# A change to a kernel

A Trainium2 kernel in raw Bass. Each change is traced through the code before it is run; then its result is given, and at the end why.

## The inputs

From the reference program:

~~~python
kernel_name = 'mk_lm_tower_d1_tok_ids2048_r4_105da2'
~~~

The reference program's inputs, by name, type and shape:

~~~text
x: int32 [16, 512]
L0_tok_emb_table: float32 [50257, 128]
L0_tok_conv_w: float32 [128, 128, 3]
L0_tok_conv_b: float32 [128]
L0_tok_spos0: float32 [128, 128]
L0_tok_spos1: float32 [128, 128]
L0_attn_Wq: float32 [512, 512]
L0_attn_bq: float32 [512]
L0_attn_Wk: float32 [512, 512]
L0_attn_bk: float32 [512]
L0_attn_Wv: float32 [512, 512]
L0_attn_bv: float32 [512]
L0_attn_Wout: float32 [512, 512]
L0_attn_bout: float32 [512]
L0_ffn_ln_gamma: float32 [512]
L0_ffn_ln_beta: float32 [512]
L0_ffn_spline_bases: float32 [64, 8, 16]
L0_ffn_spline_slopes: float32 [64, 8, 16]
L0_ffn_output_scale: float32 [64]
~~~

## The kernel

This version passes the check below. Parts that the changes do not touch are left out, as marked.

~~~python
from contextlib import ExitStack
import numpy as np
import concourse.bass as bass
from concourse import mybir
F32 = mybir.dt.float32
F32R = mybir.dt.float32r
BF16 = mybir.dt.bfloat16
I32 = mybir.dt.int32
ALU = mybir.AluOpType
ACT = mybir.ActivationFunctionType
X_AXIS = mybir.AxisListType.X
P = 128
B = 16
T = 512
C = 128
R = 4
H, DH = 16, 32
G = 4
HG = H // G
KT = T // P
SLOTS = G * KT
NT = 64
DS = 8
CL = 8
GRID = 16
LN_EPS = 1e-5
BIG = 1e30
# ... lines 28 to 83 stand in the diff
LN2_STEPS = 19
# ... lines 85 to 91 stand in the diff
    for b in range(B - 2, B + 1):
        batch(b)
def present(n):
    return not isinstance(n, int) or 0 <= n < B
def wait(eng, sem, value):
    if isinstance(value, int) and value <= 0:
        return
    eng.wait_ge(sem, value)
def apart(eng, carrier):
    eng.sem_inc(carrier, 1)
def build(nc, io):
    with ExitStack() as ctx:
        def sb(name, shape, dt=F32):
            return ctx.enter_context(nc.sbuf_tensor(name, shape, dt))
        def ps(name, shape):
            return ctx.enter_context(nc.psum_tensor(name, shape, F32))
        def sem(name):
            return ctx.enter_context(nc.semaphore(name))
# ... lines 110 to 114 left out
        wo = sb("wo", [P, KT, T])
# ... lines 116 to 118 left out
        attn_t = sb("attn_t", [P, KT, T])
        back_h = sb("back_h", [P, R, T])
        h_emb = sb("h_emb", [P, 2 + T])
        h_rest = sb("h_rest", [P, R - 1, T])
        qk_part = [sb(f"qk_{p}", [P, 2, T], F32R) for p in ("hi", "lo")]
        recip = sb("recip", [P, T])
        emb = sb("emb", [P, KT, C])
        sel = sb("sel", [P, KT, C])
        sel_t = sb("sel_t", [P, T])
        posenc = sb("posenc", [P, KT, C])
        xf = sb("xf", [P, 2, T])
        sign = sb("sign", [P, 2, T], BF16)
# ... lines 131 to 137 stand in the diff
        spos = sb("spos", [P, 2, C])
        ident = sb("ident", [P, P])
        ones = sb("ones", [P, P])
        bqk = sb("bqk", [P, 2, G])
        token_ids = sb("token_ids", [P, KT], I32)
        sel_stat = sb("sel_stat", [P, 4, KT])
        row_max = sb("row_max", [P, HG * KT])
        shift = sb("shift", [P, 2 * HG * KT], F32R)
        shift_t = sb("shift_t", [2 * HG * KT, P], F32R)
# ... lines 147 to 160 left out
        key = sb("key", [P, NT])
# ... lines 162 to 178 left out
        tile_sign = sb("tile_sign", [NT, DS])
        def onehots(n):
            return xf[:, n % 2, 0:R * NT].rearrange("p (r t) -> p r t", t=NT)
        def onehot_t4(n):
            return (prob, v, attn_t, back_h)[n // 4][0:NT, n % 4, :]
        def onehot_t(n, r):
            return onehot_t4(n)[:, r * P:(r + 1) * P]
        def by_token(buf):
            return buf.rearrange("p a b -> p (a b)").rearrange("p (k j) -> p k j", j=DS)
        def grids(buf):
            return buf.rearrange("p (r j g) -> p r j g", r=R, j=DS)
# ... lines 190 to 196 stand in the diff
            return grids(h_rest[:, n % 2, :])
        def mask(n):
            return grids(recip[:, :] if n % 2 else h_rest[:, 2, :])
        ps_t = ps("ps_t", [P, 2, T])
        ps_m = ps("ps_m", [P, 2, T])
        ps_u = ps("ps_u", [P, 2, T])
        ps_v = ps("ps_v", [P, T])
        ps_s = ps("ps_s", [P, T])
        const_in = sem("const_in")
        weight_in = sem("weight_in")
        weight_hi = sem("weight_hi")
        weight_lo = sem("weight_lo")
# ... lines 209 to 214 stand in the diff
        front_mm = sem("front_mm")
        h_emb_ready = sem("h_emb_ready")
        conv_ready = sem("conv_ready")
# ... lines 218 to 231 left out
        k_mm = sem("k_mm")
        v_mm = sem("v_mm")
        v_ready = sem("v_ready")
# ... lines 235 to 241 stand in the diff
        shift_mm = sem("shift_mm")
        shift_t_ready = sem("shift_t_ready")
        shift_in = sem("shift_in")
# ... lines 245 to 250 stand in the diff
        back_in = sem("back_in")
        bout_added = sem("bout_added")
        h2_ready = sem("h2_ready")
# ... lines 254 to 266 left out
        sync_carrier = sem("sync_carrier")
# ... lines 268 to 282 left out
        def wait_bank(pe, b, name):
            at = [u for u, _ in ORDER].index(name)
            for back in range(1, 3 * len(ORDER)):
                k = at - back
                turn, k = k // len(ORDER), k % len(ORDER)
                before, offset = ORDER[k]
                if BANK[before] == BANK[name] and present(b + turn + offset):
                    s, per, within = freed[before]
                    wait(pe, s, (b + turn + offset) * per + within)
                    return
        def unit_bank(name):
            return ps_u[:, BANK[name], :]
        def h_tile(r):
            return h_emb[:, 2:2 + T] if r == 0 else h_rest[:, r - 1, :]
        def next_group(b, g):
            return (b, g + 1) if g < G - 1 else (b + 1, 0)
        def group_before(b, g):
            return (b, g - 1) if g > 0 else (b - 1, G - 1)
        out_rows = io["out"].rearrange("b (r p) t -> b r p t", p=P)
        x_ids = io["x"].rearrange("b (p t) -> b p t", t=KT)
        block = ctx.enter_context(nc.Block())
        @block.sync
        def _(sp):
            weights = [(prob, "WqT"), (v, "WkT"), (attn_t, "WvT"), (wo, "WoT")]
# ... lines 307 to 313 stand in the diff
                     (bqk[:, 0, :], io["bq"]), (bqk[:, 1, :], io["bk"]),
                     (iota_tile[:, :], io["iota_tile"].partition_broadcast(P)),
                     (tile_tie[:, :], io["tile_tie"].partition_broadcast(P)),
                     (cluster_tie[:, :], io["cluster_tie"].partition_broadcast(P)),
                     (iota_grid[:, :], io["iota_grid"].partition_broadcast(P)),
                     (row_base[:, :, :], io["row_base"]),
                     (table[:, 0:128], io["bases"].rearrange("t j g -> t (j g)")),
                     (table[:, 128:256], io["slopes"].rearrange("t j g -> t (j g)")),
                     (table[:, 256:257], io["oscale"].rearrange("(t o) -> t o", o=1))]
            assert len(loads) == CONST_LOADS
            sp.dma_start(token_ids[:, :], x_ids[0]).then_inc(ids_in, 16)
            for dst, src in loads:
                sp.dma_start(dst, src).then_inc(const_in, 16)
            for dst, name in weights:
                sp.dma_start(dst[:, :, :], io[name].rearrange("(c p) n -> p c n", p=P)).then_inc(weight_in, 16)
            sp.wait_ge(setup_vec, 5)
            sp.dma_start(recip[0:1, :].rearrange("o (t j) -> o t j", j=DS), tile_sign[:, :]).then_inc(sign_row, 16)
            def spill(n, r):
# ... lines 332 to 342 stand in the diff
                sp.wait_ge(qk_lo_ready, k + 1)
                for i in range(HG):
                    sp.dma_start(stack[low:low + DH, g, i, :], lo[DH * i:DH * (i + 1), :]).then_inc(stack_in, 16)
                sp.wait_ge(stack_hi, 64 * (k + 1))
                apart(sp, sync_carrier)
                sp.dma_start(stack[again:again + DH, g, :, :], stack[0:DH, g, :, :]).then_inc(stack_in, 16)
            def shift_rows(n, g):
                sp.wait_ge(shift_t_ready, n * G + g + 1)
                for part in range(2):
                    row = SCORE_ROWS + part
                    sp.dma_start(q_stack[row:row + 1, g, :, :].bitcast(F32).rearrange("o i (q c) -> o (i q) c", c=P),
# ... lines 354 to 360 stand in the diff
                        if name == "EX":
                            sp.wait_ge(h_emb_ready, n + 1)
                            spill(n, 0)
                        elif name in ("EXT0", "EXT1"):
                            which = int(name[-1])
                            sp.wait_ge(ext_ready, 2 * n + which + 1)
                            spill(n, 2 * which + 1)
                        elif name == "CONV":
                            sp.wait_ge(conv_ready, n + 1)
                            spill(n, 2)
                        elif name[0] in "QK":
                            to_stack(n, int(name[1]), "QK".index(name[0]))
                        elif name[:2] == "MT":
                            shift_rows(n, int(name[2]))
                    if t in NORM_SLOT and present(b - 1):
                        n, r = b - 1, NORM_SLOT.index(t)
# ... lines 377 to 383 stand in the diff
                    if t == RELOAD_SLOT and present(b):
                        sp.wait_ge(spilled, 64 * (b + 1))
                        apart(sp, sync_carrier)
                        wait(sp, base_out, 64 * b)
                        apart(sp, sync_carrier)
                        for r in range(R):
                            sp.dma_start(back_h[:, r, :], out_rows[b, r]).then_inc(back_in, 16)
            run_batches(sp, batch)
            sp.wait_ge(spilled, 64 * B)
            sp.wait_ge(base_out, 64 * B)
            sp.wait_ge(scattered, 16 * B * R)
        @block.tensor
        def _(pe):
            mm = nc.tensor.matmul
            def transposes(out, ins, n_cols=P):
                for j, a in enumerate(ins):
                    last = nc.tensor.transpose(out[:, j * n_cols:(j + 1) * n_cols], a, ident[:, :])
                return last
            def product3(out, lhs, rhs, c):
                for a, w in ((0, 0), (1, 0), (0, 1)):
                    last = mm(out, lhs(a), rhs(w), start=(c == 0 and a == w), stop=(c == KT - 1 and w == 1))
                return last
            def unit(b, name, n, part):
                bank = unit_bank(name)
                j = int(name[-1]) if name[-1].isdigit() else 0
                if part == 0:
# ... lines 410 to 423 left out
                    elif name[:3] == "OUT":
                        pe.wait_ge(attn_ready, G * n + G)
                    elif name[:2] == "MT":
                        pe.wait_ge(shift_ready, 2 * (G * n + j) + 2)
                    wait_bank(pe, b, name)
                if name == "EX":
                    transposes(bank, [emb[:, t, :] for t in range(KT)]).then_inc(front_mm, 1)
                elif name in ("SEL0T", "SEL1T"):
                    transposes(bank, [sel[:, t, :] for t in range(KT)]).then_inc(front_mm, 1)
                elif name == "CONV":
                    last = mm(bank, conv_w[:, part, :], h_emb[:, part:part + T], start=(part == 0), stop=(part == 2))
                    if part == 2:
                        last.then_inc(front_mm, 1)
                elif name[:3] == "EXT":
                    mm(bank, spos[:, j, :], sel_t[:, :], start=True, stop=True).then_inc(front_mm, 1)
                elif name == "XCT":
                    transposes(bank, [h_rest[:, 1, t * P:(t + 1) * P] for t in range(KT)]).then_inc(front_mm, 1)
                elif name[:2] == "ZT":
                    transposes(bank, [h_tile(r)[:, j * P:(j + 1) * P] for r in range(R)]).then_inc(z_mm, 1)
                elif name[0] in "QK":
                    w, done = (wq, q_mm) if name[0] == "Q" else (wk, k_mm)
                    last = product3(bank, lambda a: w[a][:, part, j * P:(j + 1) * P], lambda a: z_t[a][:, part, :], part)
                    if part == KT - 1:
                        last.then_inc(done, 1)
                elif name[0] == "V":
                    last = product3(bank, lambda a: z_t[a][:, part, j * P:(j + 1) * P], lambda a: wv[a][:, part, :], part)
                    if part == KT - 1:
                        last.then_inc(v_mm, 1)
                elif name[:3] == "OUT":
                    last = mm(bank, attn_t[:, part, j * P:(j + 1) * P], wo[:, part, :], start=(part == 0), stop=(part == KT - 1))
                    if part == KT - 1:
                        last.then_inc(out_mm, 1)
                elif name[:2] == "MT":
                    nc.tensor.transpose(bank[0:2 * HG * KT, 0:P], shift[:, :].bitcast(F32), ident[:, :]).then_inc(shift_mm, 1)
            def batch(b):
# ... lines 459 to 470 stand in the diff
                        elif step[0] == "S" and present(b):
                            i = step[1]
                            if kt == 0 and i == 0:
                                pe.wait_ge(shift_in, 32 * (G * b + g + 1))
                            wait(pe, prob_ready, 64 * b + 4 * t + i - 1)
                            mm(ps_t[:, i % 2, :], k_stack[0:SHIFT_ROWS, g, i, kt * P:(kt + 1) * P],
                               q_stack[0:SHIFT_ROWS, g, i, :], start=True, stop=True).then_inc(score_mm, 1)
                        elif step[0] == "U" and present(b + step[2]):
                            unit(b, step[1], b + step[2], step[3])
                    if present(b):
                        pe.wait_ge(prob_ready, 64 * b + 4 * t + 4)
# ... lines 482 to 488 stand in the diff
                               start=(kt == 0), stop=(kt == KT - 1))
                        for i in range(HG):
                            last = mm(ps_s[DH * i:DH * (i + 1), :], ones[:, 0:DH], prob[:, i, :],
                                      start=(kt == 0), stop=(kt == KT - 1))
                        last.then_inc(attn_mm, 1)
            pe.wait_ge(sign_row, 16)
            pe.wait_ge(setup_vec, 2)
            mm(unit_bank("EX"), ones[0:1, :], recip[0:1, :], start=True, stop=True).then_inc(sign_bcast, 1)
# ... lines 497 to 502 stand in the diff
            nc.tensor.transpose(ps_m[0:NT, 0, 0:P], tile_max[:, :], ident[:, :])
            nc.tensor.transpose(ps_m[0:NT, 1, 0:P], tile_min[:, :], ident[:, :]).then_inc(fin_pe, 1)
            for n in range(B):
# ... lines 506 to 508 left out
                for r in range(R):
                    last = nc.tensor.transpose(ps_u[0:NT, n % 2, r * P:(r + 1) * P], onehots(n)[:, r, :], ident[:, :])
                last.then_inc(fin_pe, 1)
            pe.wait_ge(fin_vec, 1 + B)
            for n in range(B):
                pe.wait_ge(fin_act, n + 1)
                for r in range(R):
                    k = 3 * (n * R + r)
                    last = mm(ps_s[:, k:k + 3], onehot_t(n, r), table[:, 256:259], start=True, stop=True)
            last.then_inc(fin_pe, 1)
            for n in range(B):
# ... lines 520 to 522 left out
                for r in range(R):
                    last = mm(pair[:, r // 2, (r % 2) * 256:(r % 2) * 256 + 256], onehot_t(n, r), table[:, 0:256],
                              start=True, stop=True)
                last.then_inc(fin_pe, 1)
        @block.scalar
        def _(act):
            a = nc.scalar.activation
            for k, (src, dst) in enumerate(((prob, wq), (v, wk), (attn_t, wv))):
                act.wait_ge(weight_in, 16 * 4)
                a(dst[0][:, :, :], src[:, :, :], ACT.Copy).then_inc(weight_hi, 1)
# ... lines 533 to 539 left out
            def sel_exps(n, which, src):
                act.wait_ge(sel_max, 2 * n + which + 1)
                wait(act, front_mm, 7 * n + (2 if which else -1))
                for t in range(KT):
                    last = a(sel[:, t, :], src[:, t, :], ACT.Exp, bias=sel_stat[:, 1, t:t + 1],
                             accum_out=sel_stat[:, 2, t:t + 1])
                last.then_inc(sel_exp, 1)
            def unit(b, name, n):
                bank = unit_bank(name)
                j = int(name[-1]) if name[-1].isdigit() else 0
                if name == "EX":
                    act.wait_ge(front_mm, 7 * n + 1)
                    wait(act, z_mm, KT * n)
                    a(h_emb[:, 2:2 + T].rearrange("c (p t) -> c t p", t=KT),
                      bank.rearrange("c (t p) -> c t p", t=KT), ACT.Copy).then_inc(h_emb_ready, 1)
# ... lines 555 to 558 left out
                elif name in ("SEL0T", "SEL1T"):
                    j = int(name[3])
                    act.wait_ge(front_mm, 7 * n + (6 if j else 2))
                    wait(act, front_mm, 7 * n + (4 if j else 0))
                    a(sel_t[:, :], bank, ACT.Copy).then_inc(sel_t_ready, 1)
                elif name[:3] == "EXT":
                    act.wait_ge(front_mm, 7 * n + (7 if j else 4))
                    wait(act, z_mm, KT * n)
                    out = h_rest[:, 2 * j, :]
                    if j == 0:
                        out, bank = out.rearrange("c (p t) -> c t p", t=KT), bank.rearrange("c (t p) -> c t p", t=KT)
                    a(out, bank, ACT.Copy).then_inc(ext_ready, 1)
                elif name == "CONV":
                    act.wait_ge(front_mm, 7 * n + 3)
                    wait(act, z_mm, KT * n)
                    a(h_rest[:, 1, :], bank, ACT.Identity, bias=conv_b[:, 0:1]).then_inc(conv_ready, 1)
                elif name[:2] == "ZT":
                    act.wait_ge(z_mm, KT * n + j + 1)
                    wait(act, k_mm, G * n)
                    wait(act, v_mm, KT * n)
                    a(z_t[0][:, j, :], bank, ACT.Copy).then_inc(z_hi, 1)
# ... lines 580 to 602 stand in the diff
                    if present(n) and t in NORM_SLOT:
                        r = NORM_SLOT.index(t)
                        act.wait_ge(ln2_pool, LN2_STEPS * (R * n + r + 1))
                        wait(act, route_vec, ROUTE_STEPS * (R * n + r - 2) + CHOOSE_STEPS + 1)
# ... lines 607 to 611 left out
                    if present(n) and t in SIGN_SLOT:
                        r = SIGN_SLOT.index(t)
                        act.wait_ge(xf_ready, R * n + r + 1)
                        wait(act, route_vec, ROUTE_STEPS * (R * n + r - 2) + 1)
                        a(sign[:, r % 2, :], xf[:, r % 2, :], ACT.Sign).then_inc(sign_ready, 1)
            run_batches(act, batch)
            act.wait_ge(base_out, 64 * B)
            for n in range(B):
                act.wait_ge(fin_pe, 2 + n)
                a(onehot_t4(n), ps_u[0:NT, n % 2, :], ACT.Copy).then_inc(fin_act, 1)
        @block.vector
        def _(dve):
            vec = nc.vector
            vec.memset(k_stack[SCORE_ROWS:P, :, :, :].bitcast(F32), 1.0).then_inc(setup_vec, 1)
# ... lines 626 to 629 left out
            vec.memset(tile_min[:, :], BIG).then_inc(setup_vec, 1)
            dve.wait_ge(const_in, 16 * CONST_LOADS)
            vec.reduce_sum(mean_slope[:, :], table[:, 128:256].rearrange("t (j g) -> t j g", g=GRID), X_AXIS).then_inc(setup_vec, 1)
            dve.wait_ge(setup_vec, 3)
            vec.tensor_scalar(tile_sign[:, :], mean_slope[:, :], 0.0, None, ALU.is_lt).then_inc(setup_vec, 1)
            dve.wait_ge(setup_vec, 4)
            vec.scalar_tensor_tensor(tile_sign[:, :], mean_slope[:, :], 0.0, tile_sign[:, :],
# ... lines 637 to 642 stand in the diff
            dve.wait_ge(weight_lo, 3)
            def embed(n):
                dve.wait_ge(rows_in, 64 * (n + 1))
                vec.scalar_tensor_tensor(emb[:, :, :], emb[:, :, :], float(np.sqrt(np.float32(C))), posenc[:, :, :],
                                         ALU.mult, ALU.add).then_inc(emb_ready, 1)
# ... lines 648 to 650 left out
            def selection_max(n, which, src):
                chain(n, 2 * which + 1, vec.reduce_max(sel_stat[:, 0, :], src, X_AXIS))
                ins = vec.tensor_scalar(sel_stat[:, 1, :], sel_stat[:, 0, :], -1.0, None, ALU.mult)
                ins.then_inc(sel_max, 1)
            def selection_norm(n, which):
                dve.wait_ge(sel_exp, 2 * n + which + 1)
                chain(n, 2 * which + 2, vec.reciprocal(sel_stat[:, 3, :], sel_stat[:, 2, :]))
                vec.tensor_tensor(sel[:, :, :], sel[:, :, :], sel_stat[:, 3, :].unsqueeze(2).to_broadcast([P, KT, C]),
                                  ALU.mult).then_inc(sel_ready, 1)
            def unit(b, name, n):
                bank = unit_bank(name)
# ... lines 662 to 665 left out
                elif name == "XCT":
                    dve.wait_ge(front_mm, 7 * n + 5)
                    selection_max(n, 1, bank.rearrange("p (t c) -> p t c", t=KT))
                elif name[:2] == "ZT":
                    dve.wait_ge(z_hi, KT * n + j + 1)
                    vec.tensor_tensor(z_t[1][:, j, :], bank, z_t[0][:, j, :].bitcast(F32), ALU.subtract).then_inc(z_lo, 1)
                elif name[0] in "QK":
                    which = "QK".index(name[0])
# ... lines 674 to 683 stand in the diff
                    vec.tensor_tensor(back_h[:, j, :], bank, back_h[:, j, :], ALU.add).then_inc(h2_ready, 1)
                    dve.wait_ge(h2_ready, R * n + j + 1)
                    vec.bn_stats(stats2[:, j, :], back_h[:, j, :]).then_inc(ln2_stats, 1)
                    dve.wait_ge(ln2_stats, 2 * (R * n + j) + 1)
                    wait(dve, ln2_pool, LN2_STEPS * (R * (n - 1) + j + 1))
# ... lines 689 to 701 stand in the diff
                    apart(dve, dve_carrier)
                    for r in range(R):
                        last = vec.bn_aggr(mv1[:, r, :], stats1[:, r, :])
                    last.then_inc(ln1_stats, 1)
            def route(n, r):
                first = ROUTE_STEPS * (R * n + r)
# ... lines 708 to 725 left out
                wait(dve, masked, R * n + r - 1)
# ... lines 727 to 731 left out
            def pick(n, r):
                first = ROUTE_STEPS * (R * n + r) + CHOOSE_STEPS
# ... lines 734 to 752 left out
            def routing(b, t):
                for slot, stage in ((PICK_SLOT, pick), (ROUTE_SLOT, route)):
                    if t in slot and present(b - 1):
                        for count in stage(b - 1, slot.index(t)):
                            yield
                            dve.wait_ge(route_vec, count)
            def batch(b):
                for t in range(SLOTS):
                    g, kt = divmod(t, KT)
# ... lines 762 to 771 stand in the diff
                        vec.tensor_scalar(shift[:, 0:16], row_max[:, :], -1.0, None, ALU.mult).then_inc(shift_ready, 1)
                        dve.wait_ge(shift_ready, 2 * group + 1)
                        vec.scalar_tensor_tensor(shift[:, 16:32], row_max[:, :], -1.0, shift[:, 0:16].bitcast(F32),
# ... lines 775 to 801 stand in the diff
                            unit(b, step[1], b + step[2])
                        elif step[0] == "S" or step[0] == "U":
                            next(between, None)
                    assert normed >= HG
                    for _ in between:
# ... lines 807 to 815 stand in the diff
                ins.then_inc(fin_vec, 1)
                chain_end[0] += 1
                dve.wait_ge(fin_vec, chain_end[0])
            for n in range(B):
# ... lines 820 to 827 left out
            dve.wait_ge(fin_pe, 2 + B)
# ... lines 829 to 845 left out
            for n in range(B):
                pair = (ps_t, ps_m)[n % 2]
                dve.wait_ge(fin_pe, 3 + B + n)
# ... lines 849 to 855 left out
                vec.tensor_tensor(w, tab[:, :, 1], here.unsqueeze(3).to_broadcast(shape), ALU.mult).then_inc(fin_vec, 1)
# ... lines 857 to 861 left out
                vec.tensor_tensor(delta[:, n], grid_val[:, :, :], scale[:, n * R:(n + 1) * R].unsqueeze(2).to_broadcast([P, R, DS]),
                                  ALU.mult).then_inc(fin_delta, 1)
        @block.gpsimd
        def _(pool):
            gp = nc.gpsimd
            def gather(n):
                pool.wait_ge(ids_in, 16 * (n + 1))
                if not isinstance(n, int) or n > 0:
                    pool.wait_ge(front_mm, 7 * (n - 1) + 1)
                    pool.wait_ge(sel_exp, 2 * (n - 1) + 1)
                apart(pool, pool_carrier)
                for t in range(KT):
                    gp.indirect_dma_start(out=emb[:, t, :], out_offset=None, in_=io["emb_table"],
                                          in_offset=bass.IndirectOffsetOnAxis(ap=token_ids[:, t:t + 1], axis=0)).then_inc(rows_in, 16)
# ... lines 876 to 882 left out
            def stepper(sem_, first):
                done = [0]
                def step(ins):
                    done[0] += 1
                    ins.then_inc(sem_, 1)
                    pool.wait_ge(sem_, first + done[0])
                return step, done
            def ln1(n):
                pool.wait_ge(ln1_stats, n + 1)
                wait(pool, z_ready, R * n)
                step, done = stepper(ln1_pool, LN1_STEPS * n)
                apart(pool, pool_carrier)
                step(gp.tensor_scalar(scr1[:, 0, :], mv1[:, :, 1], LN_EPS, None, ALU.add))
                rsqrt(step, rstd1[:, :], scr1[:, 0, :], scr1[:, 1, :], R)
                step(gp.tensor_tensor(shift1[:, :], mv1[:, :, 0], rstd1[:, :], ALU.mult))
                apart(pool, pool_carrier)
                step(gp.tensor_scalar(shift1[:, :], shift1[:, :], -1.0, None, ALU.mult))
                assert done[0] == LN1_STEPS
            def ln2(n, r):
                pool.wait_ge(ln2_stats, 2 * (R * n + r) + 2)
                wait(pool, base_ready, R * (n - 1) + r + 1)
                step, done = stepper(ln2_pool, LN2_STEPS * (R * n + r))
                mean, var = mv2[:, r, 0:1], mv2[:, r, 1:2]
                s, a, tmp, c = (scr2[:, k:k + 1] for k in range(4))
                apart(pool, pool_carrier)
                step(gp.tensor_scalar(s, var, LN_EPS, None, ALU.add))
                rsqrt(step, a, s, tmp, 1)
                step(gp.tensor_tensor(s, var, a, ALU.mult))
                step(gp.tensor_tensor(s, s, a, ALU.mult))
                apart(pool, pool_carrier)
                step(gp.tensor_scalar(s, s, LN_EPS, None, ALU.add))
                rsqrt(step, c, s, tmp, 1)
                step(gp.tensor_tensor(coef[:, r, 2:3], a, c, ALU.mult))
                apart(pool, pool_carrier)
                step(gp.tensor_scalar(coef[:, r, 0:1], a, 1.0, None, ALU.add))
                apart(pool, pool_carrier)
                step(gp.tensor_scalar(tmp, mean, -1.0, None, ALU.mult))
                step(gp.tensor_tensor(coef[:, r, 1:2], tmp, a, ALU.mult))
                step(gp.tensor_tensor(coef[:, r, 3:4], tmp, coef[:, r, 2:3], ALU.mult))
                assert done[0] == LN2_STEPS
            def affine(n, r):
                pool.wait_ge(xn_ready, R * n + r + 1)
                x = xf[:, r % 2, :]
                gp.tensor_tensor(x, x, gamma[:, :], ALU.mult).then_inc(xg_ready, 1)
                pool.wait_ge(xg_ready, R * n + r + 1)
                gp.tensor_tensor(x, x, beta[:, :], ALU.add).then_inc(xf_ready, 1)
            def signed(n, r):
                pool.wait_ge(sign_ready, R * n + r + 1)
                s = sign[:, r % 2, :]
                gp.tensor_tensor(s, s, slope_sign[:, :], ALU.mult).then_inc(signed_ready, 1)
            def mask_xf(n, r):
                pool.wait_ge(route_vec, ROUTE_STEPS * (R * n + r) + CHOOSE_STEPS)
                x = xf[:, r % 2, :].rearrange("p (t j) -> p t j", j=DS)
# ... lines 936 to 960 stand in the diff
            for n in range(B):
                pool.wait_ge(fin_delta, n + 1)
                for r in range(R):
                    gp.indirect_dma_start(out=rows8, out_offset=bass.IndirectOffsetOnAxis(ap=place[:, n, r:r + 1], axis=0),
                                          in_=delta[:, n, r, :], in_offset=None, compute_op=ALU.add).then_inc(scattered, 16)
def kernel(**inputs):
# ... lines 967 to 969 left out
    arg = {k: np.ascontiguousarray(a) for k, a in inputs.items()}
    half = C // 2
    depths = np.arange(half, dtype=f32)[None, :] / f32(half)
    angles = np.arange(T, dtype=f32)[:, None] * (f32(1.0) / f32(10000.0) ** depths)
    tiles = np.arange(NT)
    data = {
        "x": arg["x"], "emb_table": arg["L0_tok_emb_table"],
# ... lines 977 to 983 stand in the diff
        "ident": np.eye(P, dtype=f32),
        "iota_tile": tiles.astype(f32), "tile_tie": (NT // CL - 1 - tiles % (NT // CL)).astype(f32),
        "cluster_tie": (CL - 1 - np.arange(CL)).astype(f32), "iota_grid": np.arange(GRID).astype(f32),
        "row_base": (NT * (np.arange(B)[None, :, None] * R * P + np.arange(R)[None, None, :] * P
# ... lines 988 to 990 left out
    arrays, io = {}, {}
    for name, a in data.items():
        a = np.ascontiguousarray(a)
        arrays[f"in_{name}"] = a
        io[name] = nc.dram_tensor(f"in_{name}", a.shape, mybir.dt.from_np(a.dtype), kind="ExternalInput").ap()
    io["out"] = nc.dram_tensor("out_h", (B, R * P, T), F32, kind="ExternalOutput").ap()
    build(nc, io)
    return run(nc, [arrays], core_ids=[0]).results[0]["out_h"]
~~~

## The check

Each version is built for the chip and then run in the instruction-level simulator with its race detector on. The run must end, and the outputs must be finite and agree with the reference within bounds. A version can fail by a data race, a semaphore race, a deadlock, NaN or inf, wrong values, a read of memory that it has not written, or a refusal by the build. The simulator fills memory that was never written with NaN and refuses most reads of bytes that still belong to an earlier tile.

## Change 1, to the kernel above

~~~diff
--- before.py
+++ after.py
@@ -28,56 +28,70 @@
 SCORE_ROWS = 3 * DH
 SHIFT_ROWS = SCORE_ROWS + 2
 UNITS = [
-    [("EX", 1), ("V3", 0)],
-    [("OUT0", -1), ("SEL0T", 1)],
-    [("OUT1", -1), ("CONV", 1), ("EXT0", 1)],
+    [("V3", 0)],
+    [("OUT0", -1)],
+    [("OUT1", -1)],
     [("MT1", 0), ("OUT2", -1), ("OUT3", -1)],
-    [("XCT", 1), ("Q3", 0)],
-    [("K3", 0), ("SEL1T", 1)],
-    [("EXT1", 1)],
-    [("MT2", 0)],
-    [("ZT0", 1), ("ZT1", 1)],
-    [("ZT2", 1), ("ZT3", 1), ("Q0", 1)],
-    [("K0", 1), ("Q1", 1)],
-    [("MT3", 0), ("K1", 1)],
-    [("Q2", 1)],
-    [("V0", 1)],
-    [("V1", 1), ("K2", 1)],
-    [("MT0", 1), ("V2", 1)],
+    [("Q3", 0)],
+    [("K3", 0)],
+    [("ZT0", 1), ("ZT1", 1), ("ZT2", 1), ("ZT3", 1)],
+    [("MT2", 0), ("Q0", 1)],
+    [("K0", 1), ("EX", 2)],
+    [("Q1", 1)],
+    [("V0", 1), ("SEL0T", 2)],
+    [("MT3", 0), ("K1", 1), ("CONV", 2)],
+    [("Q2", 1), ("EXT0", 2), ("XCT", 2)],
+    [("K2", 1)],
+    [("V1", 1), ("SEL1T", 2)],
+    [("MT0", 1), ("V2", 1), ("EXT1", 2)],
 ]
 ORDER = [u for slot in UNITS for u in slot]
 BANK = {name: k % 2 for k, (name, _) in enumerate(ORDER)}
 PARTS = {"Q": KT, "K": KT, "V": KT, "O": KT, "C": 3}
-MAX_STEPS = [range(0, 6), range(6, 12), range(12, 16), range(16, 16)]
-NORM_SLOT = [2, 4, 6, 9]
-SIGN_SLOT = [3, 5, 7, 10]
-ROUTE_SLOT = [4, 6, 8, 11]
-PICK_SLOT = [5, 7, 9, 12]
+MAX_STEPS = [range(0, 4), range(4, 10), range(10, 16), range(16, 16)]
+LN2_SLOT = [2, 3, 4, 5]
+NORM_SLOT = [4, 6, 8, 10]
+SIGN_SLOT = [5, 7, 9, 11]
+ROUTE_SLOT = [6, 8, 10, 12]
+PICK_SLOT = [7, 9, 11, 13]
 RELOAD_SLOT = 12
-def slot_steps(t):
-    parts = [("U", name, off, p) for name, off in UNITS[t] for p in range(PARTS.get(name[0], 1))]
-    others = []
-    maxima = list(MAX_STEPS[t % KT])
-    for i in range(HG):
-        others.append(("S", i))
-        share = -(-len(maxima) // (HG - i))
-        others += [("M", m) for m in maxima[:share]]
-        maxima = maxima[share:]
-    steps, placed = [], 0
-    for k, step in enumerate(others):
-        steps.append(step)
-        while placed < len(parts) and placed * len(others) < (k + 1) * len(parts):
-            steps.append(parts[placed])
-            placed += 1
-    steps += parts[placed:]
-    out, ready = [], []
-    for step in steps:
-        out.append(step)
-        out += ready
-        ready = []
-        if step[0] == "U" and step[3] == PARTS.get(step[1][0], 1) - 1:
-            ready = [("E", step[1], step[2])]
-    return out + ready
+IDS_SLOT = 0
+GATHER_SLOT = 3
+EMBED_SLOT = 6
+SEL_NORM_SLOT = [10, 14]
+STATS_SLOT = [0, 1]
+LN1_SLOT = 2
+Z_SLOT = 5
+def interleave(a, b):
+    keyed = [((k + 0.5) / len(x), which, step) for which, x in enumerate((a, b)) for k, step in enumerate(x)]
+    return [step for _, _, step in sorted(keyed, key=lambda e: e[:2])]
+def order_of_slots():
+    slots = []
+    for t in range(SLOTS):
+        parts = [("U", name, off, p) for name, off in UNITS[t] for p in range(PARTS.get(name[0], 1))]
+        rest = interleave([("M", m) for m in MAX_STEPS[t % KT]], parts)
+        steps = [("S", 0), ("S", 1)]
+        for i in range(2, HG):
+            steps += rest[:1] + [("S", i)]
+            rest = rest[1:]
+        slots.append(steps + rest)
+    flat = [(t, step) for t in range(SLOTS) for step in slots[t]]
+    outs = {}
+    for k, (t, (kind, *unit)) in enumerate(flat):
+        if kind == "U" and unit[2] == PARTS.get(unit[0][0], 1) - 1:
+            at = k + 1 + EVAC_DELAY.get(unit[0][:2], 3)
+            for ahead in range(k + 1, at):
+                t2, (kind2, *other) = flat[ahead % len(flat)]
+                if kind2 == "U" and BANK[other[0]] == BANK[unit[0]]:
+                    at = ahead
+                    break
+            outs.setdefault(at % len(flat), []).append(("E", unit[0], unit[1] - (at >= len(flat))))
+    ordered = [[] for _ in range(SLOTS)]
+    for k, (t, step) in enumerate(flat):
+        ordered[t] += outs.get(k, []) + [step]
+    return ordered
+EVAC_DELAY = {"MT": 1}
+SLOT_STEPS = order_of_slots()
 CONST_LOADS = 20
 FRONT_STEPS = 5
 LN1_STEPS = 8
@@ -85,7 +99,7 @@
 CHOOSE_STEPS = 9
 ROUTE_STEPS = 17
 def run_batches(eng, batch):
-    for b in range(-1, 2):
+    for b in range(-2, 2):
         batch(b)
     with eng.Fori(2, B - 2) as b:
         batch(b)
@@ -131,7 +145,7 @@
         gamma = sb("gamma", [P, T])
         beta = sb("beta", [P, T])
         bout = sb("bout", [P, T])
-        bv = sb("bv", [P, T])
+        bv = sb("bv", [P, KT])
         slope_sign = sb("slope_sign", [P, T], BF16)
         conv_w = sb("conv_w", [P, 3, C])
         conv_b = sb("conv_b", [P, 1])
@@ -190,7 +204,7 @@
         tok = gamma[:, 0:3 * B * R].rearrange("p (c k) -> p c k", c=3)
         span = gamma[:, 3 * B * R:4 * B * R]
         place = beta[:, 0:B * R].bitcast(I32).rearrange("p (b r) -> p b r", r=R)
-        grid_val = bv[:, 0:R * DS].rearrange("p (r j) -> p r j", j=DS)
+        grid_val = gamma[:, 4 * B * R:4 * B * R + R * DS].rearrange("p (r j) -> p r j", j=DS)
         cell, above, cell_int = by_token(sel[:, :, :]), by_token(emb[:, :, :]), by_token(posenc[:, :, :].bitcast(I32))
         delta = sel_t[:, :].rearrange("p (b r j) -> p b r j", b=B, r=R)
         def work(n):
@@ -209,6 +223,7 @@
         setup_vec = sem("setup_vec")
         sign_row = sem("sign_row")
         sign_bcast = sem("sign_bcast")
+        bias_mm = sem("bias_mm")
         ids_in = sem("ids_in")
         rows_in = sem("rows_in")
         emb_ready = sem("emb_ready")
@@ -235,7 +250,8 @@
         qk_hi_ready = sem("qk_hi_ready")
         qk_lo_ready = sem("qk_lo_ready")
         stack_hi = sem("stack_hi")
-        stack_in = sem("stack_in")
+        q_stack_in = sem("q_stack_in")
+        k_stack_in = sem("k_stack_in")
         max_mm = sem("max_mm")
         max_ready = sem("max_ready")
         shift_ready = sem("shift_ready")
@@ -245,6 +261,7 @@
         score_mm = sem("score_mm")
         prob_ready = sem("prob_ready")
         attn_mm = sem("attn_mm")
+        raw_ready = sem("raw_ready")
         recip_ready = sem("recip_ready")
         attn_ready = sem("attn_ready")
         out_mm = sem("out_mm")
@@ -307,7 +324,7 @@
             loads = [(posenc[:, :, :], io["posenc"].rearrange("(p t) c -> p t c", t=KT)),
                      (ident[:, :], io["ident"]),
                      (gamma[:, :], io["gamma"].partition_broadcast(P)), (beta[:, :], io["beta"].partition_broadcast(P)),
-                     (bout[:, :], io["bout"].partition_broadcast(P)), (bv[:, :], io["bv"].partition_broadcast(P)),
+                     (bout[:, :], io["bout"].partition_broadcast(P)), (bv[:, :], io["bv"]),
                      (conv_w[:, :, :], io["conv_w"].rearrange("k i o -> i k o")),
                      (conv_b[:, :], io["conv_b"].rearrange("(p o) -> p o", o=1)),
                      (spos[:, 0, :], io["spos0"]), (spos[:, 1, :], io["spos1"]),
@@ -332,11 +349,10 @@
                 sp.dma_start(out_rows[n, r], h_tile(r)).then_inc(spilled, 16)
             def to_stack(n, g, which):
                 k = n * 8 + 2 * g + which
+                stack_in = (q_stack_in, k_stack_in)[which]
                 stack = (k_stack if which else q_stack)[:, :, :, :].bitcast(F32)
                 hi, lo = (qk_part[p][:, which, :].bitcast(F32) for p in (0, 1))
                 again, low = (DH, 2 * DH) if which else (2 * DH, DH)
-                wait(sp, stack_in, 80 * k)
-                apart(sp, sync_carrier)
                 sp.wait_ge(qk_hi_ready, k + 1)
                 for i in range(HG):
                     sp.dma_start(stack[0:DH, g, i, :], hi[DH * i:DH * (i + 1), :]).then_inc(stack_hi, 16)
@@ -354,7 +370,7 @@
                                  shift_t[part * 16:part * 16 + 16, :].bitcast(F32)).then_inc(shift_in, 16)
             def batch(b):
                 for t in range(SLOTS):
-                    for kind, name, offset in [s for s in slot_steps(t) if s[0] == "E"]:
+                    for kind, name, offset in [s for s in SLOT_STEPS[t] if s[0] == "E"]:
                         n = b + offset
                         if not present(n):
                             continue
@@ -377,7 +393,8 @@
                         sp.wait_ge(base_ready, n * R + r + 1)
                         apart(sp, sync_carrier)
                         sp.dma_start(out_rows[n, r], back_h[:, r, :]).then_inc(base_out, 16)
-                    if t == 4 and present(b + 2):
+                    first = isinstance(b, int) and b == -2
+                    if t == IDS_SLOT and present(b + 2) and not first:
                         sp.wait_ge(rows_in, 64 * (b + 2))
                         apart(sp, sync_carrier)
                         sp.dma_start(token_ids[:, :], x_ids[b + 2]).then_inc(ids_in, 16)
@@ -459,12 +476,13 @@
                 for t in range(SLOTS):
                     g, kt = divmod(t, KT)
                     mn, mg = next_group(b, g)
-                    for step in slot_steps(t):
+                    for step in SLOT_STEPS[t]:
                         if step[0] == "M" and present(mn):
                             s = step[1]
                             i, qt = divmod(s, KT)
                             if s == 0:
-                                pe.wait_ge(stack_in, 80 * (8 * mn + 2 * mg + 2))
+                                pe.wait_ge(q_stack_in, 80 * (G * mn + mg + 1))
+                                pe.wait_ge(k_stack_in, 80 * (G * mn + mg + 1))
                             wait(pe, max_ready, 64 * mn + 16 * mg + s - 1)
                             mm(ps_m[:, s % 2, :], q_stack[0:SCORE_ROWS, mg, i, qt * P:(qt + 1) * P],
                                k_stack[0:SCORE_ROWS, mg, i, :], start=True, stop=True).then_inc(max_mm, 1)
@@ -482,7 +500,7 @@
                         if g == 0:
                             pe.wait_ge(v_ready, KT * b + kt + 1)
                         if kt == 0:
-                            wait(pe, attn_ready, G * b + g)
+                            wait(pe, raw_ready, G * b + g)
                         for i in range(HG):
                             hh = HG * g + i
                             mm(ps_v[DH * i:DH * (i + 1), :], v[:, kt, DH * hh:DH * (hh + 1)], prob[:, i, :],
@@ -497,6 +515,11 @@
             pe.wait_ge(setup_vec, 6)
             pe.wait_ge(const_in, 16 * CONST_LOADS)
             pe.wait_ge(weight_in, 16 * 4)
+            pe.wait_ge(setup_vec, 7)
+            for c in range(KT):
+                last = mm(unit_bank("EX"), sel[:, c, :], wo[:, c, :], start=(c == 0), stop=(c == KT - 1))
+            last.then_inc(bias_mm, 1)
+            pe.wait_ge(setup_vec, 8)
             pe.wait_ge(weight_lo, 3)
             run_batches(pe, batch)
             pe.wait_ge(route_vec, ROUTE_STEPS * R * B)
@@ -580,23 +603,37 @@
                 elif name[0] in "QK":
                     which = "QK".index(name[0])
                     act.wait_ge((q_mm, k_mm)[which], G * n + j + 1)
-                    wait(act, stack_in, 80 * (8 * n + 2 * j + which - 1))
+                    wait(act, (q_stack_in, k_stack_in)[which], 80 * (G * n + j))
                     a(qk_part[0][:, which, :], bank, ACT.Identity, bias=bqk[:, which, j:j + 1]).then_inc(qk_hi_ready, 1)
+                elif name[0] == "V":
+                    act.wait_ge(v_mm, KT * n + j + 1)
+                    wait(act, attn_mm, 16 * (n - 1) + 12 + j + 1)
+                    a(v[:, j, :], bank, ACT.Copy).then_inc(v_ready, 1)
                 elif name[:2] == "MT":
                     act.wait_ge(shift_mm, G * n + j + 1)
                     wait(act, shift_in, 32 * (G * n + j))
                     a(shift_t[:, :], bank[0:2 * HG * KT, 0:P], ACT.Copy).then_inc(shift_t_ready, 1)
+            def raw(n, g):
+                if not present(n):
+                    return
+                act.wait_ge(attn_mm, 16 * n + 4 * g + 4)
+                wait(act, attn_ready, G * n + g)
+                a(recip[:, :], ps_s[:, :], ACT.Copy)
+                wait(act, out_mm, R * n)
+                a(attn_t[:, g, :], ps_v[:, :], ACT.Copy).then_inc(raw_ready, 1)
             def batch(b):
                 for t in range(SLOTS):
-                    if t == 8 and present(b + 1):
+                    if t == Z_SLOT and present(b + 1):
                         z_tiles(b + 1)
-                    for step in slot_steps(t):
+                    for step in SLOT_STEPS[t]:
                         if step[0] == "S" and present(b):
                             i = step[1]
                             act.wait_ge(score_mm, 64 * b + 4 * t + i + 1)
                             if i == 0:
                                 wait(act, attn_mm, 16 * b + t)
                             a(prob[:, i, :], ps_t[:, i % 2, :], ACT.Exp, scale=float(DH) ** -0.5).then_inc(prob_ready, 1)
+                        if step == ("S", 1) and t % KT == 0:
+                            raw(*group_before(b, t // KT))
                         elif step[0] == "E" and present(b + step[2]):
                             unit(b, step[1], b + step[2])
                     n = b - 1
@@ -637,6 +674,11 @@
                                      ALU.is_gt, ALU.subtract).then_inc(setup_vec, 1)
             dve.wait_ge(sign_bcast, 1)
             vec.tensor_copy(slope_sign[:, :], unit_bank("EX")).then_inc(setup_vec, 1)
+            for c in range(KT):
+                last = vec.tensor_scalar(sel[:, c, :], ones[:, :], bv[:, c:c + 1], None, ALU.mult)
+            last.then_inc(setup_vec, 1)
+            dve.wait_ge(bias_mm, 1)
+            vec.tensor_tensor(bout[:, :], unit_bank("EX"), bout[:, :], ALU.add).then_inc(setup_vec, 1)
             for k, (src, dst) in enumerate(((prob, wq), (v, wk), (attn_t, wv))):
                 dve.wait_ge(weight_hi, k + 1)
                 vec.tensor_tensor(dst[1][:, :, :], src[:, :, :], dst[0][:, :, :].bitcast(F32), ALU.subtract).then_inc(weight_lo, 1)
@@ -674,10 +716,6 @@
                     dve.wait_ge(qk_hi_ready, 8 * n + 2 * j + which + 1)
                     vec.scalar_tensor_tensor(qk_part[1][:, which, :], bank, bqk[:, which, j:j + 1],
                                              qk_part[0][:, which, :].bitcast(F32), ALU.add, ALU.subtract).then_inc(qk_lo_ready, 1)
-                elif name[0] == "V":
-                    dve.wait_ge(v_mm, KT * n + j + 1)
-                    wait(dve, attn_mm, 16 * (n - 1) + 12 + j + 1)
-                    vec.tensor_tensor(v[:, j, :], bank, bv[:, :], ALU.add).then_inc(v_ready, 1)
                 elif name[:3] == "OUT":
                     dve.wait_ge(out_mm, R * n + j + 1)
                     dve.wait_ge(bout_added, R * n + R)
@@ -689,13 +727,13 @@
                     apart(dve, dve_carrier)
                     vec.bn_aggr(mv2[:, j, :], stats2[:, j, :]).then_inc(ln2_stats, 1)
             def ln1(n, t):
-                if t == 5:
+                if t == STATS_SLOT[0]:
                     dve.wait_ge(h_emb_ready, n + 1)
                     dve.wait_ge(conv_ready, n + 1)
                     dve.wait_ge(ext_ready, 2 * n + 1)
                     for r in range(R - 1):
                         vec.bn_stats(stats1[:, r, :], h_tile(r))
-                if t == 7:
+                if t == STATS_SLOT[1]:
                     dve.wait_ge(ext_ready, 2 * n + 2)
                     chain(n, 5, vec.bn_stats(stats1[:, R - 1, :], h_tile(R - 1)))
                     wait(dve, ln1_pool, LN1_STEPS * n)
@@ -762,10 +800,8 @@
                     mn, mg = next_group(b, g)
                     an, ag = group_before(b, g)
                     group = G * mn + mg
-                    if t == 1 and present(b + 1):
-                        selection_norm(b + 1, 0)
-                    if t == 5 and present(b + 1):
-                        selection_norm(b + 1, 1)
+                    if t in SEL_NORM_SLOT and present(b + 2):
+                        selection_norm(b + 2, SEL_NORM_SLOT.index(t))
                     if kt == KT - 1 and present(mn):
                         dve.wait_ge(max_ready, 16 * group + 16)
                         wait(dve, shift_mm, group)
@@ -775,27 +811,23 @@
                                                  ALU.mult, ALU.subtract).then_inc(shift_ready, 1)
                     between = routing(b, t)
                     normed = 0 if kt == 0 and present(an) else HG + 1
-                    seen = 0
-                    for step in slot_steps(t):
+                    for step in SLOT_STEPS[t]:
                         if step[0] == "M":
-                            seen += 1
                             if present(mn):
                                 k = step[1]
                                 dve.wait_ge(max_mm, 16 * group + k + 1)
                                 if k == 0:
                                     wait(dve, shift_ready, 2 * group)
                                 vec.reduce_max(row_max[:, k:k + 1], ps_m[:, k % 2, :], X_AXIS).then_inc(max_ready, 1)
-                            if normed < HG and seen > 1:
+                            if normed < HG:
                                 if normed == 0:
-                                    dve.wait_ge(attn_mm, 16 * an + 4 * ag + 4)
-                                    wait(dve, attn_ready, G * an + ag)
+                                    dve.wait_ge(raw_ready, G * an + ag + 1)
                                 cols = slice(normed * P, (normed + 1) * P)
-                                vec.reciprocal(recip[:, cols], ps_s[:, cols]).then_inc(recip_ready, 1)
+                                vec.reciprocal(recip[:, cols], recip[:, cols]).then_inc(recip_ready, 1)
                                 normed += 1
                                 if normed == HG:
                                     dve.wait_ge(recip_ready, 16 * an + 4 * ag + 4)
-                                    wait(dve, out_mm, R * an)
-                                    vec.tensor_tensor(attn_t[:, ag, :], ps_v[:, :], recip[:, :], ALU.mult).then_inc(attn_ready, 1)
+                                    vec.tensor_tensor(attn_t[:, ag, :], attn_t[:, ag, :], recip[:, :], ALU.mult).then_inc(attn_ready, 1)
                             else:
                                 next(between, None)
                         elif step[0] == "E" and present(b + step[2]):
@@ -807,9 +839,8 @@
                         pass
                     if present(b + 1):
                         ln1(b + 1, t)
-                    if t == 12 and present(b + 2):
+                    if t == EMBED_SLOT and present(b + 2):
                         embed(b + 2)
-            embed(0)
             run_batches(dve, batch)
             chain_end = [0]
             def step(ins):
@@ -936,25 +967,20 @@
                 gp.tensor_tensor(x, x, onehot[:, r % 2, :].unsqueeze(2).to_broadcast([P, NT, DS]), ALU.mult).then_inc(masked, 1)
             def batch(b):
                 for t in range(SLOTS):
-                    if t in (1, 2, 3) and present(b - 1):
-                        for name, _ in UNITS[t]:
-                            if name[:3] == "OUT":
-                                ln2(b - 1, int(name[3]))
+                    if t == GATHER_SLOT and present(b + 2):
+                        gather(b + 2)
+                    if t == LN1_SLOT and present(b + 1):
+                        ln1(b + 1)
                     if present(b - 1):
-                        for slot, stage in ((ROUTE_SLOT, mask_xf), (SIGN_SLOT, signed), (NORM_SLOT, affine)):
+                        for slot, stage in ((ROUTE_SLOT, mask_xf), (SIGN_SLOT, signed), (NORM_SLOT, affine), (LN2_SLOT, ln2)):
                             if t in slot:
                                 stage(b - 1, slot.index(t))
-                    if t == 4 and present(b + 2):
-                        gather(b + 2)
-                    if t == 7 and present(b + 1):
-                        ln1(b + 1)
                     if t == RELOAD_SLOT + 1 and present(b):
                         pool.wait_ge(back_in, 64 * (b + 1))
                         for r in range(R):
                             gp.tensor_tensor(back_h[:, r, :], back_h[:, r, :], bout[:, :], ALU.add).then_inc(bout_added, 1)
-            pool.wait_ge(setup_vec, 2)
+            pool.wait_ge(setup_vec, 8)
             pool.wait_ge(const_in, 16 * CONST_LOADS)
-            gather(0)
             run_batches(pool, batch)
             pool.wait_ge(base_out, 64 * B)
             rows8 = io["out"].rearrange("b s (t j) -> (b s t) j", j=DS)
@@ -977,7 +1003,7 @@
         "conv_w": arg["L0_tok_conv_w"].transpose(2, 1, 0), "conv_b": arg["L0_tok_conv_b"],
         "spos0": arg["L0_tok_spos0"], "spos1": arg["L0_tok_spos1"],
         "WqT": arg["L0_attn_Wq"].T, "WkT": arg["L0_attn_Wk"].T, "WvT": arg["L0_attn_Wv"].T, "WoT": arg["L0_attn_Wout"].T,
-        "bq": arg["L0_attn_bq"].reshape(G, P).T, "bk": arg["L0_attn_bk"].reshape(G, P).T, "bv": arg["L0_attn_bv"], "bout": arg["L0_attn_bout"],
+        "bq": arg["L0_attn_bq"].reshape(G, P).T, "bk": arg["L0_attn_bk"].reshape(G, P).T, "bv": arg["L0_attn_bv"].reshape(KT, P).T, "bout": arg["L0_attn_bout"],
         "gamma": arg["L0_ffn_ln_gamma"], "beta": arg["L0_ffn_ln_beta"],
         "bases": arg["L0_ffn_spline_bases"], "slopes": arg["L0_ffn_spline_slopes"], "oscale": arg["L0_ffn_output_scale"],
         "posenc": np.concatenate([np.sin(angles), np.cos(angles)], axis=-1).astype(f32),
~~~

### Trace

1. Hunks in diff order.
   - UNITS is re-timed. `EX`, `SEL0T`, `CONV`, `EXT0`, `XCT`, `SEL1T`, `EXT1` take offset 2. V0 moves from slot 13 to slot 10. `BANK` follows ORDER.
   - `order_of_slots` replaces `slot_steps` and places "E" steps after a delay, possibly wrapping into the next batch.
   - `run_batches` starts at -2.
   - `bv` becomes [P, KT], and `grid_val` moves into `gamma`.
   - New semaphores: `bias_mm`, `q_stack_in` and `k_stack_in` (replacing `stack_in`), `raw_ready`.
   - Sync: bv load, `to_stack` without its first wait, ids reload at slot 0.
   - Tensor: M waits on two stack semaphores, attention waits on `raw_ready`, a bias product in setup.
   - Scalar: V evacuation and `raw` arrive, z_tiles at slot 5.
   - Vector: bias folded into `bout`, V evacuation removed, reciprocal and multiply made in place, re-timed stats, norms and embed.
   - Pool: re-timed stages, wait `setup_vec` 8.
   - Host: bv reshaped to [P, KT].

2. Order of counters under the new UNITS. Front units run EX(8), SEL0T(10), CONV(11), EXT0 then XCT(12), SEL1T(14), EXT1(15). That is the order which `7 * n + 1` to `7 * n + 7` assume. Q and K run Q0(7), K0(8), Q1(9), K1(11), Q2(12), K2(13), Q3(4 of the next batch), K3(5), matching `k = n * 8 + 2 * g + which`. V runs 10, 14, 15, 0. All counts agree.

3. Wrapped evacuations. An E past the end gets `unit[1] - (at >= len(flat))`. EXT1 at b = -2 is n = 0; its E at b = -1 with offset 1 is also n = 0. At the far end V2 for n = 15 is issued at b = 14 and evacuated no later than b = 15, which is run. No unit is lost.

4. Token ids and gather. `gather(0)` comes at b = -2, slot 3, after `ids_in` 16. The reload is skipped at b = -2; at b = -1 it waits `rows_in` 64 and loads ids 1. `gather(1)` then waits `ids_in` 32, front_mm 1 and sel_exp 1, all produced in batch -2 slots 8 and 9. This closes.

5. Bias in setup. Vector writes `sel` as bv columns repeated and increments `setup_vec` to 7. Tensor waits 7, multiplies `sel[:, c, :]` by `wo[:, c, :]` into the EX bank with start at c = 0, and increments `bias_mm`. Vector adds it to `bout` and reaches 8. The tensor_copy of slope_sign from that bank was increment 6, waited for by Tensor. Pool waits 8 before it uses `bout`. Since attention weights sum to one, adding Wo·bv after the output product is the same arithmetic. Legal operands, one PSUM input for the add.

6. Stack semaphores. With `wait(sp, stack_in, 80 * k)` gone, can `qk_part` be overwritten while a DMA reads it? The scalar engine waits `(q_stack_in, k_stack_in)[which]` at 80 * (G * n + j), the full count for every earlier group of that kind, and vector's low part follows `qk_hi_ready`. Each kind gets 4 + 1 DMAs, 80. The stack rows themselves: Q0 of n is multiplied after the scores of group 0 of n - 1 on the same tensor queue. Closed.

7. `raw`. At slot 4 of b = 0 it waits attn_mm 4, copies ps_s to `recip` and ps_v to `attn_t`, then increments raw_ready to 1. Tensor waits `raw_ready` G * b + g before overwriting ps_v and ps_s. Attention slot 3 was issued by Tensor before slot 4, so attn_mm 4 arrives without ACT's later work. Vector normalises during four M steps of a kt = 0 slot, which meets `assert normed >= HG`. OUT0 at slot 1 finds attn_ready. Closed.

8. The moved V evacuation. The scalar engine now does `wait(act, attn_mm, 16 * (n - 1) + 12 + j + 1)` and then writes `v[:, j, :]`. The wait is needed, because `v[:, kt, ...]` is read at slot 12 + kt for the last group of batch n - 1. Where in the scalar stream does V0's E fall?
   Slot 10 has t % 4 = 2, so six M steps (4 to 9) and five parts (V0 × 4, SEL0T). Keys for M are 0.083, 0.25, 0.417, 0.583, 0.75, 0.917; for parts 0.1, 0.3, 0.5, 0.7, 0.9. The rest is M, V0p0, M, V0p1, M, V0p2, M, V0p3, M, SEL0T, M. With S0, S1, rest0, S2, rest1, S3, rest2 onward, V0p3 stands at position 11 of 15. `at = k + 1 + 3` is position 15, which is position 0 of slot 11. SEL0T follows V0 in ORDER and so has the other bank; nothing pulls the E earlier. The step goes before S0 of slot 11.

9. The same place with numbers. For n = 0 (b = -1) the value is 16 * (-1) + 13 = -3, and `wait` returns at once. For n = 1, b = 0: at the head of slot 11 the scalar engine waits `attn_mm` >= 13.
   `attn_mm` is incremented once per slot by `last.then_inc(attn_mm, 1)` for b >= 0, at the end of the slot on Tensor. The value 13 is therefore the end of slot 12 of b = 0. Before it Tensor executes `pe.wait_ge(prob_ready, 64 * b + 4 * t + 4)`: 48 for slot 11, 52 for slot 12.

10. Can anything else give these counts? `prob_ready` is incremented only by the scalar engine's Exp in "S" steps. Through slot 10 it reaches 44. The four exps of slot 11 and of slot 12 stand behind the blocked V0 evacuation in the same instruction stream. Tensor issues S0 and S1 of slot 11 (needing at most `prob_ready` 44), but S2 needs 64 * 0 + 44 + 1 = 45. So Tensor stops in slot 11 with `attn_mm` at 11, short of 13. ScalarE's queue is strict FIFO by the Trainium skill's PSUM page, so no exp can overtake the wait. The cycle is closed.

11. Did the former code have it? V0 stood in slot 13 and was evacuated by Vector, after slot 12's attention had been issued. The new slot 10 is three slots earlier, which is too early. V1 in slot 14 needs 14, the end of slot 13; V2 in slot 15 needs 15, the end of slot 14; V3 in slot 0 needs 16. Those three are in time; only V0 is not.

12. Places before the stall. Batches -2 and -1 run the front of n = 0 and 1 and the projections of n = 0 except Q3, K3 and V3. DVE's chain order 1 to 5 holds: embed at slot 6, norm at 10, XCT's E in slot 13, norm at 14, stats in slots 0 and 1. EX's write to `h_emb` waits `z_mm` KT * n, and ZT of n - 1 is at slot 6 before EX at slot 8. The `freed` table and `z_tiles` are left out. No printed access shows an unordered overlap before b = 0, slot 11.

13. Weighing. The one fault found is certain on every schedule: scalar waits for attention of slot 12, which needs exps that the scalar stream issues only after that wait. It is met for n = 1. The forecast is a hang, with no output produced.

Verdict before the run: it deadlocks (chance of passing: 3 in 100).

### Result

The version deadlocked.

~~~text
DeadlockException: Deadlock detected!
simulate(): machine quiescent with 15 timeline(s) still parked — deadlock:
  Core 0: ACT waits for PE, PE waits for ACT.
  The program has branches, so an instruction said to be still to come may never run.
  Core 0: ACT is stuck at I-5166 (Activation, kernel.py:611): attn_mm (Sem144) is 11 and must be >= 13. PE I-1696 (Matmult, kernel.py:509) would add 1, but comes 27 instructions after I-1664, where PE is stuck; 68 more instructions would add to it.
  Core 0: PE is stuck at I-1664 (Matmult, kernel.py:474): v_ready (Sem130) i
~~~

## Trying a fix

Steps 8 to 11 found this. ACT's attn_mm 11 against 13 is V0's evacuation. PE's cut line names v_ready: MT3 shares V0's bank, so PE likely stops there, before step 10's S2. V0 belongs back in slot 13, behind slot 12's exponentials; V1, V2 and V3 already comply.

~~~diff
--- before.py
+++ after.py
@@ -39,8 +39,8 @@
     [("K0", 1), ("EX", 2)],
     [("Q1", 1)],
-    [("V0", 1), ("SEL0T", 2)],
+    [("SEL0T", 2)],
     [("MT3", 0), ("K1", 1), ("CONV", 2)],
     [("Q2", 1), ("EXT0", 2), ("XCT", 2)],
-    [("K2", 1)],
+    [("V0", 1), ("K2", 1)],
     [("V1", 1), ("SEL1T", 2)],
     [("MT0", 1), ("V2", 1), ("EXT1", 2)],
~~~

V0's evacuation now falls in slot 13. ACT has issued all of slot 12's exponentials by then, so PE can raise attn_mm to 13. V0 to V3 keep their order, and BANK, ORDER and SLOT_STEPS follow UNITS. EXT0 is evacuated before V0 takes its bank, XCT before K2. The remaining risk lies beyond the old stall: routing, reloads and the loop first run there, and some of their waits are left out. Chance of passing: 77 in 100.

The patched version passed the check.

The run confirms that V0 in slot 13 ends the deadlock; the patched version was not run on a chip. The patch cures the fault and keeps the evacuation on Scalar. It gives up V0's early slot 10. Slot 12 with V0 last would likely serve too, since its evacuation would fall in slot 13. That PE stopped at MT3 is in the message: counted from the hunk headers, kernel.py:474 is the transpose of the "MT" units, and `attn_mm` at 11 puts PE in slot 11, where MT3 is the only one. That its `v_ready` wait is for V0's evacuation follows from `wait_bank` and the shared bank; the `freed` entry itself is left out.

## Why change 1 failed

An in-order engine must not wait for a count whose increments need instructions that stand later in its own stream. The code's semaphores show the cycle, and strict FIFO for ScalarE comes from the Trainium skill's PSUM page. Before the change V0 was evacuated on Vector in slot 13, outside Scalar's stream, so the exps could go on. A chip would hang too (not run).

The trace in hindsight. The forecast was right, and steps 8 to 10 decided it.

Step 10 errs only in making S2's wait the one that stops Tensor. S2 does need 45 and Tensor does stop in slot 11, but it stops earlier, at MT3's transpose between S1 and S2, which waits on v_ready for V0's bank. Either wait closes the same cycle.

Step 8 errs with "six M steps (4 to 9)": slot 10 has t % KT = 2, so `range(10, 16)`. The count of six and position 11 still hold.

Step 4 errs with "all produced in batch -2 slots 8 and 9": ids_in 32 comes from the reload at slot 0 of b = -1, still ahead of `gather(1)` at slot 3. Its timing of sel_exp rests partly on left-out lines.

The patched version, which differs from the failing one only in UNITS, passed with `raw`, the split stack semaphores and the bias fold in place. No run tested any of these alone.

To carry over. When an evacuation moves to another engine and its unit to an earlier slot, check that each count it waits for can be reached without instructions that stand later in that engine's own stream. Check too which unit next waits for its PSUM bank.
